# A change to a kernel

A Trainium2 kernel in raw Bass. Each change is traced through the code before it is run; then its result is given, and at the end why.

## The inputs

The reference program's inputs, by name, type and shape:

~~~text
L0_attn_x: float32 [4, 512, 128]
L0_attn_W_dq: float32 [64, 128]
L0_attn_W_uq: float32 [128, 64]
L0_attn_W_dkv: float32 [64, 128]
L0_attn_W_uk: float32 [128, 64]
L0_attn_W_uv: float32 [128, 64]
L0_attn_W_o: float32 [128, 128]
L0_ffn_router_w: float32 [128, 8]
L0_ffn_w0_kernel: float32 [8, 128, 688]
L0_ffn_w1_kernel: float32 [8, 128, 688]
L0_ffn_wo_kernel: float32 [8, 688, 128]
L1_attn_Wq: float32 [128, 128]
L1_attn_Wk: float32 [128, 128]
L1_attn_Wv: float32 [128, 128]
L1_attn_Wo: float32 [128, 128]
L1_attn_bo: float32 [128]
L1_ffn_Wr1: float32 [128, 32]
L1_ffn_br1: float32 [32]
L1_ffn_Wr2: float32 [32, 8]
L1_ffn_br2: float32 [8]
L1_ffn_Ws1: float32 [128, 512]
L1_ffn_bs1: float32 [512]
L1_ffn_Ws2: float32 [512, 128]
L1_ffn_bs2: float32 [128]
L1_ffn_We1: float32 [8, 128, 512]
L1_ffn_be1: float32 [8, 512]
L1_ffn_We2: float32 [8, 512, 128]
L1_ffn_be2: float32 [8, 128]
~~~

## The kernel

This version passes the check below. Parts that the changes do not touch are left out, as marked.

~~~python
from contextlib import ExitStack
import concourse.bass as bass
from concourse import mybir
F32 = mybir.dt.float32
F32R = mybir.dt.float32r
BF16 = mybir.dt.bfloat16
ALU = mybir.AluOpType
ACT = mybir.ActivationFunctionType
AX = mybir.AxisListType.X
P = 128
BATCH, SEQ, C = 4, 512, 128
TOK = BATCH * SEQ
TILES = TOK // P
QT = SEQ // P
BLOCKS = TOK // 512
EPS = 1e-5
G, E = 8, 8
GTOK = TOK // G
CAP = (int(2.0 * GTOK / E) + 3) // 4 * 4
HID0 = 688
HCH = -(-HID0 // P)
HP = 8 * -(-HID0 // (8 * HCH))
HSZ = [min(HP, HID0 - HP * c) for c in range(HCH)]
SLOTS = E * CAP
SPLITS0 = HCH // 2
SPLIT_AT = {HCH - SPLITS0 + k: slice(2 * HP * k, min(2 * HP * (k + 1), HID0)) for k in range(SPLITS0)}
OUT0 = [2, 3, 4, 7]
DOWN0 = [4, 7]
TURN = [2, 4]
RING0 = 4
EP = SLOTS // P
HID1 = 512
ICH = HID1 // P
E1 = E + 1
RH = C // 4
RING = 8
POOL_HEADS = 4
WPARTS = 3
SHARED_BANK = [6, 7, 5, 4]
NH = 16
HD = C // NH
KVL = 64
QUADS = NH // 4
UNITS = BATCH * QUADS
SCALE = float(HD) ** -0.5
NEG = -1e30
MROW = 3 * HD
MAXIMA = [(r, blocks) for r in range(4) for blocks in ((QT - 2, 0), (QT - 1,), (1,))]
NMAX = len(MAXIMA)
MAX_FIRST = [0, 2, 3, 5, 6, 8, 9, 10]
MAX_SECOND = {0: 1, 2: 4, 4: 7, 7: 11}
WEIGH = [(kt, q, q + (SEQ - P * kt) // 2) for kt in range(QT) for q in (P * kt, P * kt + (SEQ - P * kt) // 2)][:5]
WEIGH_LAST = [(QT - 2, SEQ - P, SEQ), (QT - 1, SEQ - P, SEQ)]
# ... lines 54 to 61 stand in the diff
CONST_AT = {}
CONST_N = 0
for _name, _n in CONST_PARTS:
    CONST_AT[_name] = (CONST_N, CONST_N + _n)
    CONST_N += _n
def constants():
    import numpy as np
    t = np.zeros((P, CONST_N), np.float32)
    def part(name):
        a, b = CONST_AT[name]
        return t[:, a:b]
    row = np.arange(P)[:, None]
    col = np.arange(P)[None, :]
    part("ident")[:] = row == col
    part("iota")[:] = 1 + np.arange(CAP)
    part("upper")[:] = row < col
    part("mask_qk")[:] = np.where(col > row, NEG, 0.0)
    part("mask_kq")[:] = np.where(row > col, NEG, 0.0)
    for e in range(E):
        part("sel")[e:WPARTS * E:E, e * P:(e + 1) * P] = 1.0
    part("rev")[:] = E - np.arange(E)
    lane = np.arange(P) % 32
    part("q_lo")[:, 0] = np.where(lane // HD == 1, -1.0, 0.0)
    part("k_lo")[:, 0] = np.where(lane // HD == 2, -1.0, np.where((lane == MROW) | (lane == MROW + 1), 1.0, 0.0))
    part("k_one")[:, 0] = np.where((lane == MROW) | (lane == MROW + 1), 1.0, 0.0)
    return t
class Chain:
    def __init__(self, eng, sem):
        self.eng, self.sem, self.n, self.i, self.per = eng, sem, 0, None, 0
    def step(self, ins):
        self.need(self.mark(ins))
    def mark(self, ins):
        ins.then_inc(self.sem, 1)
        self.n += 1
        return self.n
    def need(self, n):
        self.eng.wait_ge(self.sem, n if self.i is None else self.i * self.per + n)
    def loop(self, i, per):
        self.i, self.per, self.start = i, per, self.n
    def end(self, times):
        assert self.n - self.start == self.per, (self.n - self.start, self.per)
        self.n = self.start + times * self.per
        self.i = None
def program(nc, a, const, out):
    ctx = ExitStack()
    with ctx:
        where = {}
        def sb(name, shape, dt=F32):
            where[name] = -(-nc.sbuf_base // 32) * 32
            return ctx.enter_context(nc.sbuf_tensor(name, shape, dt))
        def over(name, under, skip, shape, dt):
            return nc.alloc_sbuf_tensor_at(name, shape, dt, offset=where[under] + skip)
        def sem(name):
            return ctx.enter_context(nc.semaphore(name))
        def sems(phase, names):
            return {n: sem(f"{phase}_{n}") for n in names.split()}
        K = sb("consts", [P, CONST_N])
        def const_part(name, rows=P):
            lo, hi = CONST_AT[name]
            return K[0:rows, lo:hi]
# ... lines 122 to 146 left out
        lg, ex, raw, eq, key, m1, rest, m2, place = [te("r_" + n) for n in
                                                   "lg ex raw eq key m1 rest m2 place".split()]
        m1_b, m1c_b, m2_b = te("r_m1b", BF16), te("r_m1cb", BF16), te("r_m2b", BF16)
        top, sm, rs, km, gate1, gate2, some2 = [tt("t_" + n) for n in
                                                                   "top sm rs km gate1 gate2 some2".split()]
        w1t, w2t, e2t, dent = [tt("t_" + n) for n in "w1 w2 e2 den".split()]
        rw = sb("rw", [P, E])
        warena = sb("warena", [P, max(2 * (2 * HID0 + HCH * C), E1 * HID1)])
        aarena = sb("aarena", [P, max(10 * SEQ, E1 * HID1)], F32R)
        at = [(2 * HID0 + HCH * C) * n for n in range(2)]
# ... lines 157 to 160 left out
        wo_h = over("wo_high", "aarena", 4 * EARLY * HID1, [P, 2, HCH, C], F32R)
        w_h = over("w_high", "aarena", 4 * (EARLY * HID1 + 2 * HCH * C), [P, 2, HID0], F32R)
# ... lines 163 to 175 left out
        be1c = sb("be1c", [P, E1, ICH])
        be2c = sb("be2c", [P, E1])
        u1 = sb("u1", [P, E1, HID1])
        d1 = sb("d1", [P, E1, ICH, C])
        u1l = over("u1_low", "u1", 0, [P, E1, HID1], F32R)
        d1l = over("d1_low", "d1", 0, [P, E1, ICH, C], F32R)
        ei_l = over("ei_low", "d1", 0, [P, E, G, CAP], F32R)
        u1h = over("u1_high", "aarena", 0, [P, E1, HID1], F32R)
        d1h = over("d1_high", "warena", 0, [P, E1, ICH, C], F32R)
# ... lines 185 to 199 left out
        awk, at = {}, 0
        for n, rows, cols in (("dq", KVL, C), ("uq", C, KVL), ("dkv", KVL, C), ("uk", C, KVL), ("uv", C, KVL),
                              ("o", C, C), ("q1", C, C), ("k1", C, C), ("v1", C, C), ("o1", C, C),
                              ("uqT", KVL, C), ("woT0", C, C), ("mqT", C, C), ("keffT", KVL, C), ("veff", KVL, C), ("be1_rows", E1 * ICH, P), ("be2_rows", E1, C)):
            awk[n] = eo_f[0:rows, at:at + cols]
            at += cols
        uqT, woT0, mqT, keffT, veff, be1_rows, be2_rows = [awk[n] for n in
                                                          "uqT woT0 mqT keffT veff be1_rows be2_rows".split()]
        wq_rep = sb("wq_rep", [P, NH, 4, HD])
        wk_rep = sb("wk_rep", [P, NH, 4, HD])
        wv = sb("wv", [C, C])
        wqkv = sb("wqkv", [P, 3 * C])
        woT1 = sb("woT1", [C, C])
        bo_r = sb("bo_r", [1, C])
        qs = [aarena[:, SEQ * n:SEQ * (n + 1)] for n in range(4)]
        ks = [aarena[:, SEQ * n:SEQ * (n + 1)] for n in range(4, 8)]
        qk_hi = aarena[:, 8 * SEQ:10 * SEQ].rearrange("p (k q) -> p k q", k=2)
        mx = sb("mx", [P, 2, QT, 4])
        nm = sb("nm", [4, 2, SEQ], F32R)
        vtok = XN
        va = [eo_f[:, 512 * n:512 * n + 512].rearrange("p (t r v) -> p t r v", t=QT, r=4) for n in range(4)]
        pt = wide_part(0, QT * 4 * SEQ).rearrange("p (s r q) -> p s r q", s=QT, r=4)
        osb = eo_f[:, 4 * 512:5 * 512]
        prod = wide_part(0, 2 * NH * NH * HD).rearrange("p (s x) -> p s x", s=2)
        pvp = wide_part(4, 2 * NH * HD * NH).rearrange("p (s x) -> p s x", s=2)
        o_all = ei_f[:, 0:TOK].rearrange("p (t c) -> p t c", t=TILES)
        o_T = over("o_T", "nm", 0, [P, 4 * P], F32)
        o_rows = ei_f[:, TOK:2 * TOK].rearrange("p (t c) -> p t c", t=TILES)
        qk_t = eo_f[:, 0:4 * 2 * C].rearrange("p (s c) -> p s c", s=4)
        vT_t = eo_f[:, 1024:1024 + 4 * C].rearrange("p (s d h) -> p s d h", s=4, d=HD)
        sc_t = eo_f[:, 1536:1536 + 4 * NH * NH].rearrange("p (s q k) -> p s q k", s=4, q=NH)
        pr_t = eo_f[:, 2560:2560 + 4 * NH * NH].rearrange("p (s q k) -> p s q k", s=4, q=NH)
        hmax, hsum, hrec = [sb(n, [P, 4, NH]) for n in ("hmax", "hsum", "hrec")]
        pvs = sb("pvs", [P, 2, NH, HD])
        heads_d = nc.dram_tensor("heads_d", (BATCH, NH, SEQ, HD), F32).ap()
        orec = sb("orec", [P, 16])
        otmp = sb("otmp", [P, 16, HD])
        prepared = [(uqT, KVL, C), (woT0, C, C), (wq_rep[:, :, 0:3, :], C, C), (mqT, C, C), (keffT, KVL, C), (veff, KVL, C),
                    (wk_rep[:, :, 0:3, :], C, C), (wv[:, :], C, C)] + \
                   [(wqkv[:, C * n:C * n + C], C, C) for n in range(3)] + \
                   [(woT1[:, :], C, C), (be1c[:, :, :].rearrange("p e c -> p (e c)"), P, E1 * ICH), (be2c[:, :], P, E1)]
        repeated = (2, 6)
        pairs = [ctx.enter_context(nc.psum_tensor(f"banks{n}", [P, 2, 512], F32)) for n in range(4)]
        B = [pairs[n // 2][:, n % 2, :] for n in range(8)]
        x_in, ident_in, const_in, aw_in, f0_in, f1_in, consts_up, zeros_up, x_out = [
            sem(n) for n in "x_in ident_in const_in aw_in f0_in f1_in consts_up zeros_up x_out".split()]
        vec_self, act_self, pool_self = sem("vec_self"), sem("act_self"), sem("pool_self")
        prep_ps, prep_sb = sem("prep_ps"), sem("prep_sb")
        ln = sems("ln", "var std xn xt_ps xt xl")
        split_h, split_l, d1_in = sem("split_h"), sem("split_l"), sem("d1_in")
        mx0 = sems("mx0", "w_in0 w_in1 wo_in0 wo_in1 wh wl oh ol m1 p1 m1c p2 gates gt cmb ei el hh rest")
        F0 = ("logits shifted ex disp disp_ps up gelu hid down eo eot_ps eot ct_ps ct out x")
        F1 = ("ones_row h1_ps h1 logits shifted ex dlt e2 wpad wt_ps wt wb_ps wb up silu hi rest_s rest down shared "
              "wout sum out x")
        AT = ("v_ps v va a_full a_hi a_free mx_ps mx nm_hi nm nm_dma st exp pv os heads")
        MX = "qkv_ps qkv prod made sc_ps sub ex pv_free pv o o_out rows ot_ps ot out_ps x"
        PH = [sems("f0a", F0), sems("at0", AT), sems("f0b", F0),
              sems("f1a", F1), sems("at1", MX), sems("f1b", F1)]
        for half, s in enumerate(PH):
            s["half"] = half
            s["split"] = {3: 0, 5: 1}.get(half)
            s["pass"] = {0: 0, 2: 1}.get(half)
        def projected(n):
            return 2 + n if isinstance(n, int) and n < 6 else 6
        block = ctx.enter_context(nc.Block())
        def head_products(u, slot, q0, q1):
            n = q1 - q0
            q4 = qk_t[:, slot, 0:C].rearrange("p (q d) -> p q d", q=NH)[:, q0:q1, :].unsqueeze(2).to_broadcast([P, n, NH, HD])
# ... lines 268 to 274 stand in the diff
                return u1[:, e, :], u1h[:, e, :], u1l[:, e, :]
            return [w[:, e, :, :].rearrange("p c o -> p (c o)") for w in (d1, d1h, d1l)]
        def nm_dmas(eng, s, units):
            for u, j in units:
                eng.wait_ge(s["nm"], u + 1)
                for part in range(2):
                    eng.dma_start(qs[j][MROW + part:MROW + part + 97:32, :].bitcast(F32), nm[:, part, :].bitcast(F32))\
                       .then_inc(s["nm_dma"], 16)
        @block.sync
        def _(sp):
            sp.dma_start(IDENT, const[:, 0:P]).then_inc(ident_in, 16)
            xv = a["L0_attn_x"].rearrange("b (t p) c -> p (b t) c", p=P)
            for q in range(4):
                sp.dma_start(X[:, 4 * q:4 * q + 4, :], xv[:, 4 * q:4 * q + 4, :]).then_inc(x_in, 16)
            sel_at, _ = CONST_AT["sel"]
            sp.dma_start(K[:, P:sel_at], const[:, P:sel_at]).then_inc(const_in, 16)
            sp.dma_start(K[0:VW, sel_at:], const[0:VW, sel_at:]).then_inc(const_in, 16)
            sp.dma_start(rw[:, :], a["L0_ffn_router_w"]).then_inc(f0_in, 16)
            for n, name in (("dq", "L0_attn_W_dq"), ("uq", "L0_attn_W_uq"), ("dkv", "L0_attn_W_dkv"),
                            ("uk", "L0_attn_W_uk"), ("uv", "L0_attn_W_uv"), ("o", "L0_attn_W_o"),
                            ("q1", "L1_attn_Wq"), ("k1", "L1_attn_Wk"), ("v1", "L1_attn_Wv"), ("o1", "L1_attn_Wo")):
                sp.dma_start(awk[n], a[name]).then_inc(aw_in, 16)
            sp.dma_start(bo_r[:, :], a["L1_attn_bo"].rearrange("(o c) -> o c", o=1)).then_inc(aw_in, 16)
            f1 = "L1_ffn_"
            sp.dma_start(be1_rows[0:E * ICH, :], a[f1 + "be1"].rearrange("e (c p) -> (e c) p", p=P)).then_inc(aw_in, 16)
            sp.dma_start(be1_rows[E * ICH:E1 * ICH, :], a[f1 + "bs1"].rearrange("(c p) -> c p", p=P)).then_inc(aw_in, 16)
            sp.dma_start(be2_rows[0:E, :], a[f1 + "be2"]).then_inc(aw_in, 16)
            sp.dma_start(be2_rows[E:E + 1, :], a[f1 + "bs2"].rearrange("(o c) -> o c", o=1)).then_inc(aw_in, 16)
            sp.dma_start(wr1[:, :], a[f1 + "Wr1"]).then_inc(f1_in, 16)
            sp.dma_start(br1c[:, :], a[f1 + "br1"].rearrange("(p o) -> p o", o=1)).then_inc(f1_in, 16)
            sp.dma_start(wr2[0:RH, :], a[f1 + "Wr2"]).then_inc(f1_in, 16)
            sp.dma_start(wr2[RH:RH + 1, :], a[f1 + "br2"].rearrange("(o e) -> o e", o=1)).then_inc(f1_in, 16)
            def load_up(n, e):
                for k, w in enumerate(("w0", "w1")):
                    sp.dma_start(w_f[n][:, k, :], a[f"L0_ffn_{w}_kernel"][bass.ds(e, 1), :, :].rearrange("e m h -> m (e h)"))\
                      .then_inc(mx0[f"w_in{n}"], 16)
            def load_out(n, e):
                wo = a["L0_ffn_wo_kernel"][bass.ds(e, 1), :, :].rearrange("e h m -> (e h) m")
                sp.dma_start(wo_s[n][0:HP, 0:HCH - 1, :], wo[0:HP * (HCH - 1), :].rearrange("(c p) m -> p c m", p=HP))\
                  .then_inc(mx0[f"wo_in{n}"], 16)
                sp.dma_start(wo_s[n][0:HSZ[-1], HCH - 1, :], wo[HP * (HCH - 1):HID0, :]).then_inc(mx0[f"wo_in{n}"], 16)
            def experts(s):
                for n in range(2):
                    load_up(n, n)
                    load_out(n, n)
                with sp.Fori(0, E // 2 - 1) as i:
                    for n in range(2):
                        sp.wait_ge(s["up"], HCH * (2 * i + n + 1))
                        load_up(n, 2 * i + n + 2)
                        sp.wait_ge(s["down"], 2 * i + n + 1)
                        load_out(n, 2 * i + n + 2)
            def maxima(s):
                nm_dmas(sp, s, [(0, 0), (1, 1)])
                with sp.Fori(0, 3) as i:
                    nm_dmas(sp, s, [(4 * i + 2 + n, (2 + n) % 4) for n in range(4)])
                nm_dmas(sp, s, [(14, 2), (15, 3)])
            def mixing(s):
                with sp.Fori(0, BATCH) as i:
# ... lines 333 to 345 left out
            sp.wait_ge(PH[0]["down"], E)
            experts(PH[2])
            sp.wait_ge(PH[2]["up"], HCH * E)
# ... lines 349 to 358 left out
        def _(pool):
# ... lines 360 to 368 left out
            def low_parts(s):
                def pair(i, last=False):
                    for n in range(2):
# ... lines 372 to 376 left out
                        if not (last and n == 1):
# ... lines 378 to 381 left out
                                                   ALU.subtract).then_inc(mx0["wl"], 1)
                def gate(t, half):
                    rows = wide[:, bass.ds(t, 2), :].rearrange("p t (e c) -> p t e c", e=E)
                    dst = cmb[:, 2 * half:2 * half + 2, :].rearrange("p t (e c) -> p t e c", e=E)
                    pool.tensor_tensor(dst, rows, rest[:, bass.ds(t, 2), :].unsqueeze(3).to_broadcast([P, 2, E, CAP]), ALU.mult)\
                        .then_inc(mx0["cmb"], 1)
                pool.wait_ge(mx0["gt"], s["pass"] + 1)
                pool.wait_ge(s["disp_ps"], G)
                gate(0, 0)
                with pool.Fori(0, E // 2 - 1) as i:
                    pair(i)
                pair(E // 2 - 1, last=True)
            def values(s):
                def fill(b, j):
                    pool.tensor_copy(va[j][:, :, :, 0:HD],
                                     vtok[:, bass.ds(4 * b, 4), 4 * HD * j:4 * HD * (j + 1)]
                                     .rearrange("p t (r d) -> p t r d", r=4)).then_inc(s["va"], 1)
                pool.wait_ge(s["v"], 4)
                for j in range(4):
                    ins = pool.memset(va[j][:, :, :, :], 0.0)
                ch.step(ins)
                for j in range(4):
                    pool.memset(va[j][:, :, :, HD:HD + 1], 1.0)
                for j in range(4):
                    fill(0, j)
                with pool.Fori(0, 3) as i:
                    for j in range(4):
                        pool.wait_ge(s["pv"], 4 * i + j + 1)
                        fill(i + 1, j)
            def mixing(s):
                def products(u, j):
                    pool.wait_ge(s["qkv"], u + 1)
                    if not (isinstance(u, int) and u < 2):
                        pool.wait_ge(s["sc_ps"], u - 1)
                    pool.tensor_tensor(*head_products(u, j, NH - POOL_HEADS, NH), ALU.mult).then_inc(s["prod"], 1)
                def weigh(u, j):
                    pool.wait_ge(s["ex"], u + 1)
                    if not (isinstance(u, int) and u < 2):
                        pool.wait_ge(s["pv_free"], u - 1)
                    p4 = pr_t[:, j, :, :].unsqueeze(2).to_broadcast([P, NH, HD, NH])
                    v4 = vT_t[:, j, :, :].unsqueeze(1).to_broadcast([P, NH, HD, NH])
                    pool.tensor_tensor(pvp[:, j % 2, :].rearrange("p (q d k) -> p q d k", q=NH, d=HD), p4, v4, ALU.mult)\
                        .then_inc(s["pv"], 1)
                def step(u, j, first=False, last=False):
                    if not last:
                        products(u + 1, (j + 1) % 4)
                    if not first:
                        weigh(u - 1, (j + 3) % 4)
                products(0, 0)
                step(0, 0, first=True)
                for u in range(1, 4):
                    step(u, u)
                with pool.Fori(1, BATCH - 1) as i:
                    for n in range(4):
                        step(4 * i + n, n)
                for n in range(4):
                    step(12 + n, n, last=(n == 3))
                weigh(15, 3)
# ... lines 440 to 457 stand in the diff
                        pool.wait_ge(s["sum"], (E - 1) * i + e - 1)
                    if e == E - 1 and not (isinstance(i, int) and i == 0):
                        pool.wait_ge(s["out"], i)
                    pool.tensor_tensor(total if e == E - 1 else part, part, wout[:, e % 2, :], ALU.add).then_inc(s["sum"], 1)
                for e in range(1, E):
                    add(0, e)
                with pool.Fori(1, BLOCKS) as i:
                    for e in range(1, E):
                        add(i, e)
            first_low(PH[0])
            low_parts(PH[0])
# ... lines 469 to 475 stand in the diff
        @block.scalar
        def _(act):
            roots = 0
            def norm_std(t0, t1):
                nonlocal roots
                roots += 1
                act.wait_ge(ln["var"], roots)
                act.activation(std[:, t0:t1], std[:, t0:t1], ACT.Sqrt).then_inc(ln["std"], 1)
            def norm(s):
                for q in range(4):
                    act.wait_ge(ln["xt_ps"], BLOCKS * s["half"] + q + 1)
                    dst = XT if s["split"] is None else XTH
# ... lines 488 to 495 stand in the diff
                dst, rows, cols = prepared[k]
                act.wait_ge(prep_ps, k + 1)
                src = B[k % 2][0:rows, 0:cols]
                if k in repeated:
                    src = src.rearrange("p (h d) -> p h d", h=NH).unsqueeze(2).to_broadcast([P, NH, 3, HD])
                act.activation(dst, src, ACT.Copy).then_inc(prep_sb, 1)
            def mixture0(s, first):
                norm(s)
                act.wait_ge(s["shifted"], 1)
                act.activation(ex[:, :, :], lg[:, :, :], ACT.Exp).then_inc(s["ex"], 1)
                act.activation(unused[:, :], IDENT[0:1, 0:1], ACT.Gelu_apprx_tanh)
                if not first:
                    act.wait_ge(f1_in, 16 * F1_LOADS)
                    high_weights(0, EARLY)
                if first:
                    act.wait_ge(zeros_up, 1)
                act.wait_ge(mx0["w_in0"], 32 + 16 * E * s["pass"])
                act.activation(w_h[:, :, :], w_f[0], ACT.Copy).then_inc(mx0["wh"], SPLITS0)
                for g in range(G):
                    act.wait_ge(s["disp_ps"], g + 1)
                    act.activation(ei_h[:, :, g, :], B[5 + g % 2].rearrange("p (e c) -> p e c", e=E), ACT.Copy)\
                       .then_inc(mx0["ei"], 1)
                    if first:
                        for k in range(2 * g, min(2 * g + 2, len(prepared))):
                            take(k)
                act.sem_inc(s["eo"], 2)
                def outputs(i, n):
                    act.wait_ge(s["down"], 2 * i + n + 1)
                    act.activation(eo[:, :, bass.ds(2 * i + n, 1), :].rearrange("p g e c -> p g (e c)"),
                                   B[DOWN0[n]].rearrange("p (g c) -> p g c", g=G), ACT.Copy).then_inc(s["eo"], 1)
                def high(c, i, n, first, last):
                    if c < 2:
                        rows, cc = ((HP, slice(0, HCH - 1)), (HSZ[-1], slice(HCH - 1, HCH)))[c]
                        if c == 0:
                            act.wait_ge(mx0[f"wo_in{n}"], 32 * (i + 1) + 16 * E * s["pass"])
                        act.activation(wo_h[0:rows, n, cc, :], wo_s[n][0:rows, cc, :], ACT.Copy).then_inc(mx0["oh"], 1)
                    elif c == 2 and not (first and n == 0):
                        outputs(i if n else i - 1, 1 - n)
                    elif c in SPLIT_AT and not (last and n == 1):
                        if c == min(SPLIT_AT):
                            act.wait_ge(mx0[f"w_in{1 - n}"], 32 * (i + n + 1) + 16 * E * s["pass"])
                        hc = SPLIT_AT[c]
                        act.activation(w_h[:, :, hc], w_f[1 - n][:, :, hc], ACT.Copy).then_inc(mx0["wh"], 1)
                def pair(i, first=False, last=False):
                    for n in range(2):
                        for c in range(HCH):
                            m = HSZ[c]
                            k = 2 * HCH * i + HCH * n + c
                            ring = (HCH * n + c) % RING0
                            act.wait_ge(s["up"], k + 1)
                            act.activation(hid0_f[0:m, ring, :], B[c % 2][0:m, :], ACT.Gelu_apprx_tanh).then_inc(s["gelu"], 1)
                            high(c, i, n, first, last)
                            act.wait_ge(s["hid"], k + 3)
                            act.activation(hid0_h[0:m, ring, :], hid0_f[0:m, ring, :], ACT.Copy).then_inc(mx0["hh"], 1)
                pair(0, first=True)
                with act.Fori(1, E // 2 - 1) as i:
                    pair(i)
                pair(E // 2 - 1, last=True)
                outputs(E // 2 - 1, 1)
                for g in range(G):
# ... lines 556 to 558 left out
                    if not first:
                        high_weights(EARLY + 2 * g, min(EARLY + 2 * g + 2, SPLITS))
# ... lines 561 to 563 left out
            def mixture1(s):
# ... lines 565 to 571 left out
                def hidden(k, ring, e, c, high):
                    act.wait_ge(s["up"], k + 1)
# ... lines 574 to 584 left out
                def expert(i, e):
                    for c in range(ICH):
                        hidden(BLOCKS * ICH + E * ICH * i + ICH * e + c, (ICH * e + c) % RING, e, c, c + 1 < ICH)
                        if c == 1:
                            act.wait_ge(s["wb_ps"], E * i + e + 1)
                            if not (isinstance(i, int) and i == 0 and e < 2):
# ... lines 591 to 603 left out
            def attention(s):
                norm(s)
                def hi(n, k):
                    act.wait_ge(s["a_full"], n + 1)
                    if isinstance(n, int) and 2 <= n < 6:
                        act.wait_ge(s["a_free"], n - 1)
                    act.activation(qk_hi[:, k, :], B[projected(n)], ACT.Identity, bias=(K_ONE if k else 0.0)).then_inc(s["a_hi"], 1)
                def max_hi(n, u, j):
                    act.wait_ge(s["a_full"], n + 1)
                    if not (isinstance(u, int) and u == 0):
                        act.wait_ge(s["nm_dma"], 32 * u)
                    act.activation(nm[:, 0, :], B[6][0:4, :], ACT.Identity, scale=-1.0).then_inc(s["nm_hi"], 1)
                def step(u, j, base, do):
                    n = base
                    for x in range(8):
# ... lines 619 to 623 left out
                        if x in (0, 4) and "a" in do:
                            hi(n, x // 4)
# ... lines 626 to 632 left out
                for n in range(6):
                    hi(n, n % 2)
# ... lines 635 to 650 left out
            def mixing(s):
                norm(s)
                def evacuate(u, j):
                    act.wait_ge(s["qkv_ps"], u + 1)
                    if not (isinstance(u, int) and u < 4):
# ... lines 656 to 696 left out
        def _(dve):
# ... lines 698 to 752 left out
            def mixture0(s, first):
                if first:
# ... lines 755 to 794 left out
                with dve.Fori(0, E // 2) as i:
                    for n in range(2):
                        for c in range(HCH):
# ... lines 798 to 806 left out
                            if c in TURN:
                                at = 4 * i + 2 * n + TURN.index(c)
                                dve.wait_ge(s["ct_ps"], at + 1)
                                dve.tensor_copy(wide[:, bass.ds(at, 1), :].rearrange("p t s -> p (t s)"), B[5 + TURN.index(c)])\
# ... lines 811 to 823 left out
            def mixture1(s):
# ... lines 825 to 842 left out
                for i in range(BLOCKS):
                    dve.wait_ge(s["down"], i + 1)
                    dve.tensor_scalar(shared[:, 512 * i:512 * i + 512], B[SHARED_BANK[i]], be2c[:, E:E1], None, ALU.add)\
                       .then_inc(s["shared"], 1)
                def low(i, e, c):
                    k = (ICH * e + c) % RING
                    dve.wait_ge(s["silu"], BLOCKS * ICH + E * ICH * i + ICH * e + c + 1)
                    if c == ICH - 1:
                        dve.wait_ge(s["hi"], E * i + e + 1)
                    dve.tensor_tensor(hid_l[:, k, :], hid_f[:, k, :], hid_h[:, k, :].bitcast(F32),
                                      ALU.subtract).then_inc(s["rest"], 1)
                def high(i, e):
                    k = (ICH * e + ICH - 1) % RING
                    dve.wait_ge(s["silu"], BLOCKS * ICH + E * ICH * i + ICH * (e + 1))
                    dve.tensor_copy(hid_h[:, k, :], hid_f[:, k, :]).then_inc(s["hi"], 1)
                def weigh(i, e):
                    dve.wait_ge(s["down"], BLOCKS + E * i + e + 1)
                    dve.wait_ge(s["wb"], E * i + e + 1)
                    if e > 2 or not (isinstance(i, int) and i == 0) and e < 2:
# ... lines 862 to 864 left out
                    if e == 0:
                        if not (isinstance(i, int) and i == 0):
# ... lines 867 to 873 left out
                def block(i, first=False, last=False):
                    for e in range(E):
                        nxt = (i, e + 1) if e + 1 < E else (i + 1, 0)
                        more = e + 1 < E or not last
# ... lines 878 to 884 left out
                        if e == 2 and not first:
                            add_out(i - 1)
                        if last and s["half"] + 1 < len(PH):
# ... lines 888 to 896 left out
                block(0, first=True)
                with dve.Fori(1, BLOCKS - 1) as i:
                    block(i)
                block(BLOCKS - 1, last=True)
# ... lines 901 to 905 left out
            def attention(s):
                def split(n, u, j, k):
# ... lines 908 to 926 left out
                def heads_out(n, u):
                    dve.wait_ge(s["a_full"], n + 1)
                    if not (isinstance(u, int) and u == 0):
# ... lines 930 to 940 left out
                def step(u, b, j, base, do):
                    n = base
                    for x in range(8):
# ... lines 944 to 947 left out
                        if x in (1, 5) and "a" in do:
                            split(n, u + 3, (j + 3) % 4, x // 4)
# ... lines 950 to 959 left out
                for n in range(2):
                    split(n, 0, 0, n)
                for g in range(NMAX):
                    maxima(0, 0, g)
                    if g % 2 and g < 8:
                        split(2 + g // 2, 1 + g // 4, 1 + g // 4, g // 2 % 2)
# ... lines 966 to 986 left out
            def mixing(s):
# ... lines 988 to 996 left out
                def step(u, j, score=True, exps=True, out=True):
                    last, summed = (j + 3) % 4, ch.n
                    if score:
                        dve.wait_ge(s["qkv"], u + 1)
                        if not (isinstance(u, int) and u < 2):
                            dve.wait_ge(s["sc_ps"], u - 1)
                        dve.tensor_tensor(*head_products(u, j, 0, NH - POOL_HEADS), ALU.mult).then_inc(s["made"], 1)
                    if exps:
                        dve.wait_ge(s["sc_ps"], u)
                        scores = B[4 + (j + 1) % 2][:, 0:NH * NH].rearrange("p (q k) -> p q k", q=NH)
                        top_of = ch.mark(dve.tensor_reduce(hmax[:, last, :], scores, AX, ALU.max))
# ... lines 1008 to 1010 left out
                    if exps:
                        ch.need(top_of)
                        m3 = hmax[:, last, :].unsqueeze(2).to_broadcast([P, NH, NH])
                        dve.tensor_tensor(sc_t[:, last, :, :], scores, m3, ALU.subtract).then_inc(s["sub"], 1)
# ... lines 1015 to 1018 left out
                    if exps:
                        dve.wait_ge(s["ex"], u)
                        ch.mark(dve.tensor_reduce(hsum[:, last, :], pr_t[:, last, :, :], AX, ALU.add))
# ... lines 1022 to 1060 left out
        def _(pe):
# ... lines 1062 to 1072 left out
            def give(k):
                need, lhsT, rhs = gives[k]
                _, rows, cols = prepared[k]
# ... lines 1076 to 1083 left out
            def norm(s):
                for t in range(TILES):
                    pe.wait_ge(ln["xn"], TILES * s["half"] + t + 1)
                    if t % 4 == 0 and t >= 8:
                        pe.wait_ge(ln["xt"], BLOCKS * s["half"] + t // 4 - 1)
                        if s["split"] is not None:
                            pe.wait_ge(ln["xl"], BLOCKS * s["split"] + t // 4 - 1)
# ... lines 1091 to 1099 left out
            def mixture0(s, first):
# ... lines 1101 to 1124 left out
                for g in range(G):
# ... lines 1126 to 1132 left out
                    if first:
# ... lines 1134 to 1138 left out
                def down(i, n, c):
                    if c == 0:
                        pe.wait_ge(s["eo"], 2 * i + n + 1)
                    if c in (0, HCH - 1):
                        pe.wait_ge(mx0["ol"], 2 * (E * s["pass"] + 2 * i + n) + 1 + (c > 0))
                    pe.wait_ge(mx0["rest"], HCH * (E * s["pass"] + 2 * i + n) + c + 1)
                    m = HSZ[c]
                    ring = (HCH * n + c) % RING0
                    ins = parts(B[DOWN0[n]], wo_h[0:m, n, c, :], wo_l[n][0:m, c, :], hid0_h[0:m, ring, :], hid0_l[0:m, ring, :],
                                start=(c == 0), stop=(c == HCH - 1))
                    if c == HCH - 1:
                        ins.then_inc(s["down"], 1)
                def pair(i, first=False):
                    for n in range(2):
                        xin = [v[:, bass.ds(2 * i + n, 1), :, :].rearrange("p e g c -> p (e g c)") for v in (ei_h, ei_l)]
                        for c in range(HCH):
                            m = HSZ[c]
                            hc = slice(HP * c, HP * c + m)
                            pe.wait_ge(s["hid"], 2 * HCH * i + HCH * n + c + 1)
                            if c % 2 == 0:
                                pe.wait_ge(mx0["wl"], SPLITS0 * (E * s["pass"] + 2 * i + n) + c // 2 + 1)
                            for k in range(2):
                                ins = parts(B[2 * k + c % 2][0:m, :], w_h[:, k, hc], w_l[n][:, k, hc], *xin)
                            ins.then_inc(s["up"], 1)
                            if c >= 2:
                                down(i, n, c - 2)
                            elif not (first and n == 0):
                                down(i if n else i - 1, 1 - n, HCH + c - 2)
                            if c in TURN:
                                k = TURN.index(c)
                                pe.wait_ge(mx0["cmb"], G * s["pass"] + 2 * i + n + 1)
                                for ep in range(EP):
                                    ins = pe.transpose(B[5 + k][:, P * ep:P * ep + P],
                                                       cmb[:, 2 * n + k, P * ep:P * ep + P], IDENT)
                                ins.then_inc(s["ct_ps"], 1)
                pair(0, first=True)
                with pe.Fori(1, E // 2) as i:
                    pair(i)
                for c in (HCH - 2, HCH - 1):
                    down(E // 2 - 1, 1, c)
                pe.wait_ge(s["eo"], E + 2)
                pe.wait_ge(s["ct"], TILES)
                def slots_turn(g):
                    if g >= 2:
                        pe.wait_ge(s["eot"], g - 1)
                    for ep in range(EP):
                        ins = pe.transpose(B[g % 2][:, P * ep:P * ep + P], eo[:, g, 2 * ep:2 * ep + 2, :].rearrange("p e c -> p (e c)"), IDENT)
                    ins.then_inc(s["eot_ps"], 1)
                slots_turn(0)
                for g in range(G):
                    if g + 1 < G:
                        slots_turn(g + 1)
                    pe.wait_ge(s["eot"], g + 1)
                    for t in (2 * g, 2 * g + 1):
                        for ep in range(EP):
                            ins = pe.matmul(B[OUT0[t // 4]][:, P * (t % 4):P * (t % 4) + P],
                                            wide[:, t, P * ep:P * ep + P],
                                            ei[:, g, :, :].rearrange("p a b -> p (a b)")[:, P * ep:P * ep + P],
                                            start=(ep == 0), stop=(ep == EP - 1))
                        if t % 4 == 3:
# ... lines 1199 to 1205 stand in the diff
                    if q >= 2:
                        pe.wait_ge(s["h1"], q - 1)
                    cols = slice(512 * q, 512 * q + 512)
                    parts(B[4 + q % 2][0:RH, :], wr1_h[:, :], wr1_l[:, :], XTH[:, cols], XTL[:, cols]).then_inc(s["h1_ps"], 1)
                pe.wait_ge(s["ones_row"], 1)
                pe.wait_ge(s["h1"], BLOCKS)
                for t in range(TILES):
                    ins = pe.matmul(B[4][:, E * t:E * t + E], h1[:, P * t:P * t + P], wr2[:, :], start=True, stop=True)
                ins.then_inc(s["logits"], 1)
                def up(k, block, e, c):
                    if not (isinstance(k, int) and k < ICH):
                        pe.wait_ge(s["silu"], k - ICH + 1)
                    cols = bass.ds(512 * block, 512)
                    h = slice(P * c, P * c + P)
                    parts(B[c], u1h[:, e, h], u1l[:, e, h], XTH[:, cols], XTL[:, cols]).then_inc(s["up"], 1)
# ... lines 1221 to 1227 stand in the diff
                    if i == 2:
                        pe.wait_ge(s["shifted"], 1)
                    for c in range(ICH):
                        k = ICH * i + c
                        if i + 1 < BLOCKS:
                            up(k + ICH, i + 1, E, c)
                        pe.wait_ge(s["rest_s"], k + 1)
                        ins = down(B[SHARED_BANK[i]], k % RING, E, c)
                    ins.then_inc(s["down"], 1)
                pe.wait_ge(s["wpad"], 1)
                pe.wait_ge(s["silu"], BLOCKS * ICH)
                for t in range(TILES):
                    if t % 4 == 0 and t >= 8:
                        pe.wait_ge(s["wt"], t // 4 - 1)
                    ins = pe.transpose(B[(t // 4) % 2][0:VW, P * (t % 4):P * (t % 4) + P], wpad[:, t, :], IDENT)
                    if t % 4 == 3:
                        ins.then_inc(s["wt_ps"], 1)
# ... lines 1245 to 1250 stand in the diff
                    if c == 1:
                        pe.matmul(B[4], sel_b[0:VW, P * e:P * e + P], wT[:, bass.ds(512 * i, 512)], start=True, stop=True)\
                          .then_inc(s["wb_ps"], 1)
                def turn(i):
                    pe.wait_ge(s["sum"], (E - 1) * (i + 1))
                    if not (isinstance(i, int) and i == 0):
                        pe.wait_ge(s["x"], i)
                    for k in range(4):
                        ins = pe.transpose(B[5][:, P * k:P * k + P], total[:, P * k:P * k + P], IDENT)
                    ins.then_inc(s["out"], 1)
                def block(i, first=False, last=False):
                    for e in range(E):
                        for c in range(ICH):
                            if e + 1 < E:
# ... lines 1265 to 1270 stand in the diff
                            ins = down(B[6 + e % 2], (ICH * e + c) % RING, e, c)
                        ins.then_inc(s["down"], 1)
                        if e == 1 and not first:
                            turn(i - 1)
                for c in range(ICH):
                    up_next(0, 0, c)
                block(0, first=True)
                with pe.Fori(1, BLOCKS - 1) as i:
                    block(i)
                block(BLOCKS - 1, last=True)
                turn(BLOCKS - 1)
            def attention(s):
                norm(s)
                pe.wait_ge(prep_sb, len(gives))
                pe.wait_ge(ln["xt"], BLOCKS * (s["half"] + 1))
                def project(n, b, j, k):
                    if not (isinstance(n, int) and n < 6):
                        pe.wait_ge(s["a_free"], n)
                    w = (wq_rep, wk_rep)[k][:, 4 * j:4 * j + 4, :, :].rearrange("p r s d -> p (r s d)")
                    pe.matmul(B[projected(n)], w, XT[:, bass.ds(SEQ * b, SEQ)], start=True, stop=True).then_inc(s["a_full"], 1)
                def max_rows(n, u, j):
                    pe.wait_ge(s["a_free"], n)
                    pe.wait_ge(s["mx"], NMAX * (u + 1) + 1)
                    for qt in range(QT):
                        ins = pe.transpose(B[6][0:4, P * qt:P * qt + P], mx[:, j % 2, qt, :], IDENT)
                    ins.then_inc(s["a_full"], 1)
                def heads_turn(n, u):
                    pe.wait_ge(s["a_free"], n)
                    pe.wait_ge(s["os"], u + 1)
                    for qt in range(QT):
                        ins = pe.transpose(B[6][:, P * qt:P * qt + P], osb[:, P * qt:P * qt + P], IDENT)
                    ins.then_inc(s["a_full"], 1)
                def rows_mask(u, g):
                    _, blocks = MAXIMA[g]
                    bank = B[g % 2]
                    pe.wait_ge(s["mx"], NMAX * u + g)
                    at = P * blocks[0]
                    for n, _ in enumerate(blocks):
                        pe.matmul(bank[:, at + P * n:at + P * n + P], ident_b[:, :], mask_qk_b[:, :],
                                  start=(n == 0), stop=False, skip_group_check=True)
                def rows_scores(j, g):
                    r, blocks = MAXIMA[g]
                    bank = B[g % 2]
                    h = slice(32 * r, 32 * r + 32)
                    at = 0
                    for qt in blocks:
                        hi_k = P * (qt + 1)
                        ins = pe.matmul(bank[:, at:at + hi_k], qs[j][h, P * qt:P * qt + P],
                                        ks[j][h, 0:hi_k], start=False, stop=True, skip_group_check=True)
                        at += hi_k
                    ins.then_inc(s["mx_ps"], 1)
                def rows(u, j, g):
                    rows_mask(u, g)
                    rows_scores(j, g)
                def scores(u, j, x, beside=None):
                    kt, rp = x // 2, x % 2
                    q0 = P * kt
                    if not (isinstance(u, int) and u == 0 and x < 2):
# ... lines 1329 to 1340 left out
                def weigh(u, j, kt, q0, q1):
                    if kt == 0 and q0 == 0:
                        pe.wait_ge(s["va"], u + 1)
                        if not (isinstance(u, int) and u == 0):
# ... lines 1345 to 1468 left out
~~~

## The check

Each version is built for the chip and then run in the instruction-level simulator with its race detector on. The run must end, and the outputs must be finite and agree with the reference within bounds. A version can fail by a data race, a semaphore race, a deadlock, NaN or inf, wrong values, a read of memory that it has not written, or a refusal by the build. The simulator fills memory that was never written with NaN and refuses most reads of bytes that still belong to an earlier tile.

## Change 1, to the kernel above

~~~diff
--- before.py
+++ after.py
@@ -54,8 +54,11 @@
 VW = 32
 F1_LOADS = 6
 EARLY = 4 * SLOTS // HID1
-SPLIT_ORDER = [("up", e) for e in range(EARLY)] + [("router", 0)] + [("up", e) for e in range(EARLY, E1)] + \
-              [("down", e) for e in range(E1)]
+SPLIT_FIRST = [("router", 0), ("up", E), ("down", E)]
+SPLIT_ORDER = [("up", e) for e in range(EARLY)] + SPLIT_FIRST + [("up", e) for e in range(EARLY, E)] + \
+              [("down", e) for e in range(E)]
+LOW_ORDER = SPLIT_FIRST + [(w, e) for e in range(E) for w in ("up", "down")]
+LATE = 5
 SPLITS = len(SPLIT_ORDER)
 CONST_PARTS = [("ident", P), ("upper", P), ("mask_qk", P), ("mask_kq", P), ("rev", E),
                ("q_lo", 1), ("k_lo", 1), ("k_one", 1), ("iota", CAP), ("sel", E * P)]
@@ -268,7 +271,7 @@
             k4 = qk_t[:, slot, C:2 * C].rearrange("p (k d) -> p k d", k=NH).unsqueeze(1).to_broadcast([P, n, NH, HD])
             return prod[:, slot % 2, :].rearrange("p (q k d) -> p q k d", q=NH, k=NH)[:, q0:q1, :, :], q4, k4
         def expert_weights(n):
-            which, e = SPLIT_ORDER[n]
+            which, e = n
             if which == "router":
                 return wr1[:, :], wr1_h[:, :], wr1_l[:, :]
             if which == "up":
@@ -440,18 +443,19 @@
             def bias_row(s):
                 pool.wait_ge(ln["xt"], BLOCKS * s["half"] + 1)
                 pool.memset(h1[RH:RH + 1, :], 1.0).then_inc(s["ones_row"], 1)
-            def split_weights():
-                for n in range(SPLITS):
+            def low_weights(first, last):
+                for n in LOW_ORDER[first:last]:
                     full, hi, lo = expert_weights(n)
-                    pool.wait_ge(split_h, n + 1)
+                    pool.wait_ge(split_h, SPLIT_ORDER.index(n) + 1)
                     pool.tensor_tensor(lo, full, hi.bitcast(F32), ALU.subtract).then_inc(split_l, 1)
-                pool.wait_ge(split_l, SPLITS)
             def mixture1(s):
                 bias_row(s)
                 for k in range(BLOCKS * ICH):
                     pool.wait_ge(s["silu"], k + 1)
                     pool.tensor_tensor(hid_l[:, k % RING, :], hid_f[:, k % RING, :],
                                        hid_h[:, k % RING, :].bitcast(F32), ALU.subtract).then_inc(s["rest_s"], 1)
+                if s["split"] == 0:
+                    low_weights(SPLITS - LATE, SPLITS)
                 def add(i, e):
                     pool.wait_ge(s["wout"], E * i + e + 1)
                     if e > 1:
@@ -469,7 +473,8 @@
             values(PH[1])
             first_low(PH[2])
             low_parts(PH[2])
-            split_weights()
+            low_weights(0, SPLITS - LATE)
+            pool.wait_ge(split_l, SPLITS - LATE)
             mixture1(PH[3])
             mixing(PH[4])
             mixture1(PH[5])
@@ -488,8 +493,8 @@
                     act.activation(dst[:, 512 * q:512 * q + 512], B[q % 2], ACT.Copy).then_inc(ln["xt"], 1)
             def high_weights(first, last):
                 for n in range(first, last):
-                    full, hi, _ = expert_weights(n)
-                    if n == SPLIT_ORDER.index(("down", 0)):
+                    full, hi, _ = expert_weights(SPLIT_ORDER[n])
+                    if n == SPLIT_ORDER.index(("down", E)):
                         act.wait_ge(d1_in, 16 * E1)
                     act.activation(hi, full, ACT.Copy).then_inc(split_h, 1)
             def take(k):
@@ -1199,7 +1204,7 @@
                             ins.then_inc(s["out"], 1)
             def mixture1(s):
                 norm(s)
-                pe.wait_ge(split_l, EARLY + 1)
+                pe.wait_ge(split_l, LOW_ORDER.index(("router", 0)) + 1)
                 for q in range(BLOCKS):
                     pe.wait_ge(ln["xt"], BLOCKS * s["half"] + q + 1)
                     pe.wait_ge(ln["xl"], BLOCKS * s["split"] + q + 1)
@@ -1221,7 +1226,7 @@
                 def down(bank, ring, e, c):
                     return parts(bank, d1h[:, e, c, :], d1l[:, e, c, :], hid_h[:, ring, :], hid_l[:, ring, :],
                                  start=(c == 0), stop=(c == ICH - 1))
-                pe.wait_ge(split_l, SPLITS)
+                pe.wait_ge(split_l, LOW_ORDER.index(("down", E)) + 1)
                 for c in range(ICH):
                     up(c, 0, E, c)
                 for i in range(BLOCKS):
@@ -1245,6 +1250,8 @@
                 pe.wait_ge(s["wt"], BLOCKS)
                 pe.wait_ge(s["shared"], BLOCKS)
                 def up_next(i, e, c):
+                    if c == 0 and isinstance(i, int) and i == 0:
+                        pe.wait_ge(split_l, LOW_ORDER.index(("up", e)) + 1)
                     if c == 1 and not (isinstance(i, int) and i == 0 and e == 0):
                         pe.wait_ge(s["wb"], E * i + e)
                     up(BLOCKS * ICH + E * ICH * i + ICH * e + c, i, e, c)
@@ -1265,6 +1272,8 @@
                                 up_next(i, e + 1, c)
                             elif not last:
                                 up_next(i + 1, 0, c)
+                            if c == 0 and first:
+                                pe.wait_ge(split_l, LOW_ORDER.index(("down", e)) + 1)
                             if c == 0 and not (first and e < 2):
                                 pe.wait_ge(s["wout"], E * i + e - 1)
                             pe.wait_ge(s["rest"], E * ICH * i + ICH * e + c + 1)
~~~

### Trace

1. Hunks in order.
- Constants: SPLIT_ORDER is permuted. LOW_ORDER and LATE = 5 are new.
- `expert_weights(n)` takes a tuple instead of an index.
- Pool: `split_weights` becomes `low_weights(first, last)`, which walks LOW_ORDER, waits on `split_h`, and writes wr1_l, u1l, d1l. The closing wait on `split_l` moves out. The last five run inside `mixture1` when `s["split"] == 0`.
- Pool main sequence: `low_weights(0, SPLITS - LATE)` and a wait for SPLITS - LATE.
- ACT `high_weights`: tuple lookup, and the `d1_in` wait moves to ("down", E).
- PE: the router wait, the shared wait, and new per-expert `split_l` waits in `up_next` and in `block`.

2. Numbers. GTOK = 256, CAP = 64, SLOTS = 512, EARLY = 2048//512 = 4, E1 = 9. New SPLIT_ORDER: up0..3 at 0..3, router 4, up8 5, down8 6, up4..7 at 7..10, down0..7 at 11..18. That is 19, the same total as before. LOW_ORDER: router 0, up8 1, down8 2, then up e at 3+2e and down e at 4+2e, with down7 at 18. Also 19. All weights appear once in each list.

3. Does every high part still get made? ACT calls `high_weights(0, EARLY)`, then for g = 0..7 the range 4+2g to min(6+2g, 19). g = 0 gives 4,5; g = 1 gives 6,7; g = 7 gives 18. All 19 are covered, so `split_h` reaches 19 within PH[2]. Both calls pass integers, and `SPLIT_ORDER[n]` turns them into tuples. Pool passes tuples directly from the slice. No index form is left in the printed callers.

4. d1 before down8's high copy. `if n == SPLIT_ORDER.index(("down", E))` is n = 6, the first down in the new order, and it waits `d1_in` 144. Later downs follow on the same engine. The wait used to fall at index 10 (g = 3) and now falls at g = 1. Could it deadlock? SP passes `sp.wait_ge(PH[2]["up"], HCH * E)`, which is complete before ACT's g loop because `outputs(E // 2 - 1, 1)` waits for down 8. The SP lines after that are left out. The visible gate does not depend on anything ACT makes at g = 1 or 2.

5. Overwritten ground, aarena. u1h expert 8 is float columns 4096..4607. wo_h is 2048..3583 and w_h is 3584..4959, so up8 at g = 0 now lands on w_h. Readers of w_h are PE `up` and Pool's wl subtraction. PE waits `wl` before using it, and ACT has waited `down` >= 8, which PE's last down increments after all ups. PE finishes matmuls in program order, so those reads are over. up0..3 end at 2048, below wo_h, and their early copies are untouched.

6. Overwritten ground, warena. d1h expert 8 is columns 4096..4607. The two staging halves take 2144 columns each, ending at 4288, so down8 at g = 1 lands on the tail of the second half. Its low weights are read by the PE downs; `pe.wait_ge(mx0["ol"], ...)` puts their maker before those downs, and down >= 8 puts the downs before ACT. The exact views stand in left-out lines, but any placement within the halves is finished by then.

7. In-place low parts. u1l and d1l lie over u1 and d1 at offset 0, so Pool's output overwrites its own input. ACT must have read that input first. Pool waits `SPLIT_ORDER.index(n) + 1`: router 5, up8 6, down8 7, up0 1, down0 12, up1 2, up4 8, down5 17, down7 19. ACT increments one per copy, and its queue is strict FIFO, so count index+1 includes that copy. The sequence not being monotone is harmless. Each element is replaced at its own address, with the same shape as before.
- ei_l covers d1 columns 0..4095. down8's low part goes to 4096..4607, and the rest wait on d1_in through ACT. Closed.

8. PE at the router: waits 1. LOW_ORDER[0] is the router, so both wr1_l and wr1_h (through split_h 5) exist. Shared: waits 3, covering up8 and down8. Shared `up` uses e = E and `down` uses e = E, and nothing else is read before `up_next(0, 0, 0)`.

9. PE for routed experts, first block. `up_next(0, 0, 0)` waits 4, which is up0. In block 0, e = 0, c = 0: `up_next(0, 1, 0)` waits 6 (up1), then `first` waits 5 (down0). e = 4: up5 waits 14, down4 waits 13. e = 5: up6 waits 16, down5 waits 15. e = 6: up7 18, down6 17. e = 7: `up_next(1, 0, c)` has i = 1 and no wait, but up0 was waited for already; down7 waits 19. Chunks c = 1..3 follow the c = 0 wait on the same queue. After block 0 PE has seen 19, so the Fori body and the last block need none. In PH[5] the waits are met at once.

10. Can the late five starve? Pool before PH[3] issues 14 (through up5, index 13), with `split_h` up to 16 (down4) met in PH[2]. In mixture1 it does bias_row, then 16 shared rest subtractions needing `silu` 1..16. PE supplies the shared ups after split_l 3, and nothing in that path wants more than 3. PE's next ups need 4..14, all issued earlier. The late calls wait only for split_h <= 19, already made. PE block 0 blocks at 15 for down5 until Pool reaches them, and Pool does not need `wout` before that. `add(0, 1)` comes after. There is no cycle.
- PH[5] has split 1, so the late calls do not repeat and `split_l` stays at 19.

11. The removed Pool wait. Pool used to hold until all 19 were complete; now only 14, and the late five have no Pool self-wait before `add`. What later touches their bytes? Pool's adds touch wout, part and total; mixing touches prod and pvp. u1l, d1l, u1h and d1h must all survive to PH[5], so these working buffers cannot share their bytes in a version that passes. PE readers hold the 15..19 waits.
- Could Pool's five overlap an earlier Pool write across Q7 cores? Their inputs come from DMA and ACT, not from Pool, so partition-crossing staleness does not arise.

12. Semaphore reading. `split_l` has only Pool as incrementer, with thresholds as counts of one ordered stream; `split_h` has only ACT. A threshold cannot be met by a foreign increment in the printed code. Whether left-out DVE lines wait on `split_l` cannot be seen. Operands are the same SBUF tensor_tensor forms on Pool, with no PSUM operand and no new allocation.

13. Weighing. No fault was found. The riskiest new access is PE's read of d1l[:, 5..7] in block 0 of PH[3] while Pool is still making them; `pe.wait_ge(split_l, LOW_ORDER.index(("down", e)) + 1)` closes it. The earlier d1_in wait rests partly on SP lines not shown. The forecast is a pass.

Verdict before the run: it passes the check (chance of passing: 88 in 100).

### Result

The version passed the check.

## Why change 1 passed

A near version failed with a data race:

~~~text
RaceCondition: Serialization hazard (Pool instruction with Q7 core 2 writing SBUF partitions 32-47 then Pool instruction with Q7 core 0 writing SBUF partitions 32-47): the earlier instruction is Pool instruction #140 and engine Pool is only synchronized with Pool instructions through #126 when the current instruction issues; two Q7 cores both reading, or both writing, the same 16 SBUF partitions at the same time can corrupt data and hang the Pool engine (seen on trn2 hardware). Make the Pool engine wait for the earlier instruction's completion before it issues the current one.
Earlier instruction:
[cut]
~~~

From that version to this one:

~~~diff
--- before.py
+++ after.py
@@ -475,4 +475,5 @@
             low_parts(PH[2])
             low_weights(0, SPLITS - LATE)
+            pool.wait_ge(split_l, SPLITS - LATE)
             mixture1(PH[3])
             mixing(PH[4])
~~~

The easiest break is on Pool itself, between the low-weight splits and `bias_row`. Each `u1l`/`d1l` subtraction covers partitions 0–127, so Q7 core 2 writes 32–47. `bias_row` then runs `pool.memset(h1[RH:RH+1, :], 1.0)` with RH = 32. Cores are counted from the operand's start partition, so core 0 writes there. Different cores thus write the same 16 partitions, although the tensors do not overlap. The memset's own `ln["xt"]` wait does not order it behind the splits.

`pool.wait_ge(split_l, SPLITS - LATE)` does: SPLITS - LATE is 14, exactly the number issued. The near version differs only by lacking it. Its message names core 2, then core 0, both writing 32–47. The distance from #126 to #140 is 14, so #140 is likely the last of these splits and the later instruction likely the memset. The rule comes from the message; the GPSIMD page adds that consecutive Pool instructions are no barrier between cores. The old kernel was protected by `pool.wait_ge(split_l, SPLITS)`.

The late five come after the `silu` waits. PE passes its `ones_row` wait before the shared ups that lead to `silu`, so the memset has finished before Pool's next full-width writes.

On a chip. No chip run of this version is shown, and a pass in the simulator leaves that open.

The trace in hindsight. The forecast held, but the deciding risk was missed. Step 11 asked about "an earlier Pool write across Q7 cores" and closed it on where the late five's inputs come from. That tests stale reads, not two cores writing the same partitions, and never sets the `h1` memset beside the first 14 splits.

Step 10 is false in "PE block 0 blocks at 15 for down5": at e = 5, c = 0, `up_next(0, 6, 0)` comes first and waits for 16; the wait for 15 follows. Its conclusion that there is no cycle stands.

The counts in steps 2, 3, 7 and 9 recount correctly. Steps 4 and 6 rested partly on left-out SP and view lines; the pass settles those doubts for the simulator only.

To carry over. When a closing self-wait on Pool is moved or shortened, compare the last Pool instructions before it with the next one by start partition and Q7 core, even where their tensors are disjoint; a memset starting at partition 32 puts core 0 on the partitions core 2 serves in a full-width operation.
